# A change to a kernel

A Trainium2 kernel in raw Bass. Each change is traced through the code before it is run; then its result is given, and at the end why.

## The inputs

From the reference program:

~~~python
kernel_name = 'mk_prb_d1_jaxref_r4_5f0852'
~~~

The reference program's inputs, by name, type and shape:

~~~text
L0_attn_x: float32 [4, 512, 1024]
L0_attn_Wq: float32 [1024, 1024]
L0_attn_bq: float32 [1024]
L0_attn_Wk: float32 [1024, 1024]
L0_attn_bk: float32 [1024]
L0_attn_Wv: float32 [1024, 1024]
L0_attn_bv: float32 [1024]
L0_attn_Wo: float32 [1024, 1024]
L0_attn_bo: float32 [1024]
L0_ffn_gate_q: int32 [3584, 1024]
L0_ffn_gate_s: float32 [3584, 8]
L0_ffn_up_q: int32 [3584, 1024]
L0_ffn_up_s: float32 [3584, 8]
L0_ffn_down_q: int32 [1024, 3584]
L0_ffn_down_s: float32 [1024, 28]
~~~

## The kernel

This version passes the check below. Parts that the changes do not touch are left out, as marked.

~~~python
from contextlib import ExitStack
import numpy as np
import concourse.bass as bass
from concourse import mybir
F32 = mybir.dt.float32
F16 = mybir.dt.float16
I32 = mybir.dt.int32
ALU = mybir.AluOpType
ACT = mybir.ActivationFunctionType
AX_X = mybir.AxisListType.X
P = 128
HI, LO = 0, 1
BANK = 512
def build(nc, x_in, Wq, bq, Wk, bk, Wv, bv, Wo, bo, gate_q, gate_s, up_q, up_s, down_q, down_s, out):
    B, S, H = x_in.shape
    T = B * S
    KT = H // P
    DH = 32
    NH = H // DH
    TG = P // DH
    GROUPS = P // TG
    INTER = gate_q.shape[0]
    NI = INTER // P
    TT = T // P
    HALF = T // 2
    CHUNK = T // 4
    CT = CHUNK // P
    EPS = 1e-5
    THRESH = 0.001
    INV_SQRT_D = float(np.float32(1.0 / np.sqrt(DH)))
    W_SCALE = 64.0
    W_UNSCALE = 1.0 / W_SCALE
# ... lines 33 to 35 left out
    ctx_dram = nc.dram_tensor("ctx_scratch", [TT, P, 2, KT, P], F16).ap()
    xt_dram = nc.dram_tensor("xt_scratch", [TT, P, 2, KT, P], F16).ap()
    with ExitStack() as whole:
        def sem(name):
            return whole.enter_context(nc.semaphore(name))
        def sb(stack, name, shape, dt):
            return stack.enter_context(nc.sbuf_tensor(name, shape, dt))
        ident32 = sb(whole, "ident32", [P, P], F32)
        ident16 = sb(whole, "ident16", [P, P], F16)
        bias_o = sb(whole, "bias_o", [P, KT], F32)
        psum = whole.enter_context(nc.psum_tensor("banks", [P, 8, BANK], F32))
# ... lines 47 to 56 left out
                w_rows = sb(s1, "w_rows", [P, 4, H], F32)
            with ExitStack() as s2:
                turned = sb(s2, "turned", [P, 3, P * NH], F16)
                probs_t = sb(s2, "probs_t", [P, GROUPS * P], F16)
                stacks = sb(s2, "stacks", [P, 3, NH, 4 * DH], F16)
                s_c = sb(s2, "s_c", [P, GROUPS, DH], F32)
                p_c = sb(s2, "p_c", [P, GROUPS, DH], F32)
                p_stack = sb(s2, "p_stack", [P, GROUPS, 4, DH], F16)
                ctx_32 = sb(s2, "ctx_32", [P, KT, P], F32)
                ctx_parts = sb(s2, "ctx_parts", [P, 2, KT, P], F16)
        LOWER = 74 * 1024
# ... lines 68 to 97 left out
        w_turned = sem("w_turned")
        w_hi = sem("w_hi")
        w_lo = sem("w_lo")
# ... lines 101 to 108 left out
        xn_ready = sem("xn_ready")
        x_turned = sem("x_turned")
        x_hi = sem("x_hi")
        x_lo = sem("x_lo")
        xt_stored = sem("xt_stored")
        unit_done = sem("unit_done")
        unit_copied = sem("unit_copied")
        unit_hi = sem("unit_hi")
        unit_lo = sem("unit_lo")
        batch_done = sem("batch_done")
        batch_out = [sem("batch_out_act"), sem("batch_out_dve")]
        s_done = sem("s_done")
        s_out = sem("s_out")
        row_max = sem("row_max")
        shifted = sem("shifted")
        exp_done = sem("exp_done")
        mask_done = sem("mask_done")
        sum_done = sem("sum_done")
        recip_done = sem("recip_done")
        norm_done = sem("norm_done")
        p_hi = sem("p_hi")
        p_lo = sem("p_lo")
        pv_done = sem("pv_done")
# ... lines 132 to 159 left out
        tail_added = sem("tail_added")
        res_loaded = [sem(f"res_loaded{k}") for k in range(4)]
        y_stored = sem("y_stored")
        anchors = sem("anchors")
        def anchor(eng):
            eng.sem_inc(anchors, 1)
        block = whole.enter_context(nc.Block())
        GATE, UP, DOWN = 0, 1, 2
        Q, K, V = 0, 1, 2
        STEPS = [["T0"], ["T1"], ["T2"], ["T3"], ["T4"], ["T5"], ["T6", "T7"], ["S0"], ["S1"], ["S2"],
                 ["S3"], ["T8"], ["T9"], ["T10"], ["T11"], ["X"], [], [], [], ["T12"], ["T13", "V0"],
                 ["T14", "V1"], ["T15", "V2"], ["V3"]]
        QUARTERS = len(STEPS)
        STATS_AT, ROOT_AT, NORM_AT, SHIFT_AT, EXP_AT, MASK_AT, DIVIDE_AT, P_AT = 6, 8, 9, 10, 11, 12, 13, 15
        CONTEXT_AT = 2
        LAST_UNITS = (QUARTERS - 2) // 2
        def walk(eng, first, body):
            first()
            body(1)
            with eng.Fori(2, TT - 1) as i:
                body(i)
            body(TT - 1)
            body(TT)
        NEXT_NORM = 18
        def opening(weights, first_x, quarter, next_norm, next_x):
            for w in range(4):
                weights(w)
            first_x()
            for w in range(4, 3 * KT):
                weights(w)
                quarter(w - 4)
                if w == NEXT_NORM:
                    next_norm()
            next_x()
            for s in range(3 * KT - 4, 3 * KT):
                quarter(s)
        def steps_of(i, s):
            for name in STEPS[s]:
                kind, n = name[0], int(name[1:] or 0)
                if kind == "X":
                    if not isinstance(i, int) or i + 1 < TT:
                        yield kind, n
                else:
                    yield kind, n
        def wo_half(part, n2):
            n, k = n2 // 2, 4 * (n2 % 2)
            return wo_t[:, part, k:k + 4, n * P:(n + 1) * P]
        def wo_bank():
            return psum[:, 1, :].rearrange("p (k r) -> p k r", r=P)
        def output_bank(n):
            return n % 2 if n > KT else 0
        def projects(i):
            return not (isinstance(i, int) and i == TT)
        def wait_pos(eng, s, value):
            if not isinstance(value, int) or value > 0:
                eng.wait_ge(s, value)
        BATCH_BANK = 2
        def pair(n):
            return psum[:, 4 + 2 * n:6 + 2 * n, :].rearrange("p b c -> p (b c)")
        X_TURN = 4
        def turn_of(w):
            return w if w < X_TURN else w + 1
        def rows_landed(w):
            return 16 * (w // 4 + 1) + 48 * max(0, w // 4 + 1 - 2 * KT // 4)
        def weight_pair(w):
            n = (4, 6, 2)[turn_of(w) % 3]
            return psum[:, n:n + 2, :].rearrange("p b c -> p (b c)")
        def x_pair(i):
            return pair(1) if isinstance(i, int) and i < 2 else pair(0)
        def batch_bank(m):
            return psum[:, BATCH_BANK + m % 2, :].bitcast(F16)
        def s_pair(k):
            return k % 2
        def v_pair(k):
            return (k + 1) % 2
        def block_copies(j, k, rs, engine_copy, out_sem):
            src = pair(v_pair(k)).rearrange("p (g c) -> p g c", c=P)
            for r in rs:
                for h4 in range(TG):
                    s_ap = src[r * DH:(r + 1) * DH, :, r * DH:(r + 1) * DH]\
                        .rearrange("p g (a h) -> p h a g", h=TG)[:, h4, :, :]
                    d_ap = ctx_32[h4 * DH:(h4 + 1) * DH, :, :]\
                        .rearrange("p a (g r) -> p r a g", r=TG)[:, r, :, 8 * k:8 * k + 8]
                    last = engine_copy(d_ap, s_ap)
            last.then_inc(out_sem, 1)
        def unit_view(u):
            return unit32[:, u % 2, :].rearrange("p (h d) -> p h d", d=DH)
        def stack_view(u, part):
            mat, x0 = u // 2, (u % 2) * (NH // 2)
            places = ((0, 1) if part == HI else (2, 3)) if mat == 0 else ((0, 2) if part == HI else (1, 3))
            return [stacks[:, mat, x0:x0 + NH // 2, n * DH:(n + 1) * DH] for n in places]
        def batch_dest(eng, j, m):
            if m < 8:
                wait_pos(eng, s_done, j * 4)
            else:
                wait_pos(eng, pv_done, j * 4)
            if m >= 12:
                return probs_t[:, (m - 12) * 8 * P:(m - 11) * 8 * P]
            return turned[:, m // 4, :].rearrange("p (t x) -> p t x", x=NH)[:, :, 8 * (m % 4):8 * (m % 4) + 8]
        def batch_source(m):
            return batch_bank(m) if m >= 12 else batch_bank(m).rearrange("p (x t) -> p t x", t=P)
        FIRST_DOWN = 20
        EARLY = 16 - FIRST_DOWN // 2
        def downs(t, idx):
            if idx % 2:
                return
            if idx >= FIRST_DOWN and has_prev(t):
                yield 1, (idx - FIRST_DOWN) // 2
            if idx < FIRST_DOWN and not (isinstance(t, int) and t < 2):
                yield 2, EARLY + idx // 2
        def downs_before(t, idx):
            if idx > FIRST_DOWN:
                return 16 * (t - 1) + (idx - FIRST_DOWN + 1) // 2
            if isinstance(t, int) and t < 2:
                return 0
            return 16 * (t - 2) + (EARLY + (idx + 1) // 2)
        def adds_to(idx):
            return idx - 2 * (1 + idx // 16)
        def has_prev(t):
            return not (isinstance(t, int) and t == 0)
        def has_next(t):
            return not (isinstance(t, int) and t == NI - 1)
        OUT = -1
        LEAD = 11
        TAIL = [(NI - 2, d) for d in range(EARLY, 16)] + [(NI - 1, d) for d in range(LEAD)]
# ... lines 285 to 287 left out
        def by_pool(item):
            return item[1] % 3 == (1 if item[0] == OUT else 0)
        TAIL_FROM = 16 * (NI - 2) + EARLY
        TAIL_POOL = [item for item in TAIL if by_pool(item)]
        TAIL_FAST = [item for item in TAIL if not by_pool(item)]
        def made_by(items, half):
            return 1 + max(n for n, (t, d) in enumerate(items) if t == NI - 1 and d // 8 == half)
        TURN_UP, TURN_DOWN, TURN_GATE = 5, 11, 25
        AFTER_TURN = {(TURN_UP + 1) // 2 + EARLY, (TURN_DOWN + 1) // 2 + EARLY, (TURN_GATE + 1 - FIRST_DOWN) // 2}
        def halves_of(d):
            return (1, 0) if d in AFTER_TURN else (0, 1)
        CONV_DOWN, CONV_GATE, CONV_UP = 7, 21, 27
        LAST_USE = (30, 31, 29)
        def gu_pair(n):
            return psum[:, 2 * n:2 * n + 2, :].rearrange("p b c -> p (b c)")
        def turned_weights(mat, t):
            if mat == DOWN:
                return down_t[:, :, :, :].rearrange("p a k o -> p (a k o)")[:, bass.ds((t % 2) * KT * P, KT * P)]
            return gu_t[:, mat, :, :].rearrange("p k o -> p (k o)")
        h_flat = h_parts.rearrange("p a b c d -> p (a b c d)")
        def h_part(t, half, part):
            return h_flat[:, bass.ds((t % 2) * (4 * HALF) + (half * 2 + part) * HALF, HALF)]
        def tiles(eng, body):
            body(0)
            body(1)
            with eng.Fori(2, NI - 1) as t:
                body(t)
            body(NI - 1)
        @block.tensor
        def _(pe):
            mm, turn = nc.tensor.matmul, nc.tensor.transpose
            pe.wait_ge(const_ready, 2)
            def weights(w):
# ... lines 321 to 328 left out
                for k in range(KT):
                    last = turn(weight_pair(w)[:, k * P:(k + 1) * P], w_rows[:, w % 4, k * P:(k + 1) * P],
                                ident32[:])
                last.then_inc(w_turned, 1)
            def turn_x(i):
                pe.wait_ge(xn_ready, i + 1)
# ... lines 335 to 352 left out
                for k in ks:
                    for n, (wp, xp) in enumerate(((HI, HI), (LO, HI), (HI, LO))):
                        at = (i % 2) * (2 * KT * P) + (xp * KT + k) * P
                        last = mm(psum[:, u % 2, :], xt_tile[:, :, :].rearrange("p a b -> p (a b)")[:, bass.ds(at, P)],
                                  wt[:, u // 2, wp, k, (u % 2) * BANK:(u % 2 + 1) * BANK],
                                  start=(k == 0 and n == 0), stop=(k == KT - 1 and n == 2))
                if s % 4 == 3:
                    last.then_inc(unit_done, 1)
            def batch(j, m):
                if m < 12 and m % 4 == 0:
                    pe.wait_ge(unit_lo, j * 6 + (2 * (m // 4) + 2))
                if m >= 12:
                    pe.wait_ge(p_lo, j * 4 + (m - 12 + 1))
                wait_pos(pe, batch_out[m % 2], j * 8 + m // 2)
                for n in range(8):
                    x = 8 * (m % 4) + n
                    src = stacks[:, m // 4, x, :] if m < 12 else p_stack[:, x, :, :].rearrange("p a b -> p (a b)")
                    last = turn(batch_bank(m)[:, n * P:(n + 1) * P], src, ident16[:])
                last.then_inc(batch_done, 1)
            def scores(j, k):
                if k == 0:
                    pe.wait_ge(batch_out[0], j * 8 + 4)
                    pe.wait_ge(batch_out[1], j * 8 + 4)
                    wait_pos(pe, pv_out[0], j * 4)
                    wait_pos(pe, pv_out[1], j * 4)
                elif k >= 2:
                    pe.wait_ge(s_out, j * 4 + (k - 1))
                for n in range(8):
                    at = (8 * k + n) * P
                    last = mm(pair(s_pair(k))[:, n * P:(n + 1) * P], turned[:, Q, at:at + P],
                              turned[:, K, at:at + P], start=True, stop=True)
                last.then_inc(s_done, 1)
            def head_products(j, k):
                if k == 0:
                    pe.wait_ge(batch_out[0], j * 8 + 6)
                    pe.wait_ge(batch_out[1], j * 8 + 6)
                    pe.wait_ge(s_out, j * 4 + 4)
                elif k == 1:
                    if not isinstance(j, int):
                        pe.wait_ge(x_lo, j + 3)
                        pe.wait_ge(x_hi, j + 3)
                    else:
                        pe.wait_ge(x_lo, min(j + 3, TT))
                        pe.wait_ge(x_hi, min(j + 3, TT))
                else:
                    pe.wait_ge(pv_out[0], j * 4 + (k - 1))
                    pe.wait_ge(pv_out[1], j * 4 + (k - 1))
                pe.wait_ge(batch_out[k % 2], j * 8 + (6 + k // 2 + 1))
                for n in range(8):
                    at = (8 * k + n) * P
                    last = mm(pair(v_pair(k))[:, n * P:(n + 1) * P], turned[:, V, at:at + P],
                              probs_t[:, at:at + P], start=True, stop=True)
                last.then_inc(pv_done, 1)
            def first_quarter(s):
                pe.wait_ge(w_hi, 4 * (s // 4) + 4)
                pe.wait_ge(w_lo, 4 * (s // 4) + 4)
                project(0, s)
            def turn_wo(n2):
                n, half = n2 // 2, n2 % 2
                pe.wait_ge(wo_loaded[n % 2], 16 * (n // 2 + 1))
                if n2 == 0:
                    pe.wait_ge(unit_copied, TT * 6)
                else:
                    pe.wait_ge(wo_hi, n2)
                    pe.wait_ge(wo_lo, n2)
                for k in range(4):
                    last = turn(psum[:, 1, k * P:(k + 1) * P],
                                wo_rows[:, n % 2, (4 * half + k) * P:(4 * half + k + 1) * P], ident32[:])
                last.then_inc(wo_turned, 1)
            def output_unit(n, ks):
# ... lines 423 to 436 left out
                if ks[-1] == KT - 1:
                    last.then_inc(proj_done, 1)
            def tile_2(i):
                for s in range(QUARTERS):
                    if projects(i):
                        project(i, s)
                    else:
                        if s < 2 * KT:
                            turn_wo(s)
                        if s >= 2:
                            output_unit(s // 2 - 1, range(4 * (s % 2), 4 * (s % 2) + 4))
                    for kind, n in steps_of(i, s):
                        if kind == "X":
                            turn_x(i + 1)
                        elif kind == "T":
                            batch(i - 1, n)
                        elif kind == "S":
                            scores(i - 1, n)
                        else:
                            head_products(i - 1, n)
            walk(pe, lambda: opening(weights, lambda: turn_x(0), first_quarter, lambda: None,
                             lambda: turn_x(1)), tile_2)
            def turn_q(mat, t, downs_made):
                pe.wait_ge(q_conv[mat], t + 1)
                wait_pos(pe, down_copied, 2 * downs_made - 1)
                bank = psum[:, 6, :].bitcast(F16)
                for k in range(KT):
                    last = turn(bank[:, k * P:(k + 1) * P], q_16[:, mat, k * P:(k + 1) * P], ident16[:])
                last.then_inc(q_turned[mat], 1)
            for n in range(LAST_UNITS, 4 * KT):
                if n == 4 * KT - 1:
                    pe.wait_ge(pv_out[0], TT * 4)
                    pe.wait_ge(pv_out[1], TT * 4)
                    turn_q(GATE, 0, 0)
                    pe.wait_ge(q_ready[GATE], 1)
# ... lines 472 to 489 left out
            def down_operands(t, d):
                if d == 0:
                    pe.wait_ge(q_ready[DOWN], t + 1)
                if d % 8 == 0:
                    pe.wait_ge(h_lo, t * 2 + (d // 8 + 1))
            def down_half(bank, t, d, c):
                half, ho = d // 8, d % 8
                weights = down_t[:, :, :, :].rearrange("p a k o -> p (a k o)")
                for part in (HI, LO):
                    at = (t % 2) * (4 * HALF) + ((half * 2 + part) * HALF + c * BANK)
                    last = mm(psum[:, bank, :], weights[:, bass.ds((t % 2) * (KT * P) + ho * P, P)],
                              h_flat[:, bass.ds(at, BANK)], start=(part == HI), stop=(part == LO))
                return last
            def down(t, d, n, order, order_before, turned=None):
                down_operands(t, d)
                for c in order:
                    wait_pos(pe, down_copied, 2 * n + (order_before.index(c) - 1))
                    if c == 0 and turned:
                        pe.wait_ge(q_ready[turned[0]], turned[1])
                    down_half(6 + c, t, d, c).then_inc(down_done, 1)
            pe.wait_ge(proj_out, 4 * KT)
# ... lines 511 to 531 left out
            def turn_out(u, pair_at, done, halves):
                for k in range(KT):
                    last = turn(psum[:, pair_at + k // 4, (k % 4) * P:(k % 4 + 1) * P],
                                acc[:, u // 8, k, (u % 8) * P:(u % 8 + 1) * P], ident32[:])
                    if k == KT - 1 or (halves and k == KT // 2 - 1):
                        last.then_inc(done, 1)
# ... lines 538 to 562 left out
        def _(act):
            run = nc.scalar.activation
            def weights(w):
                act.wait_ge(w_turned, w + 1)
                run(wt[:, w // KT, HI, :, (w % KT) * P:(w % KT + 1) * P],
                    weight_pair(w).rearrange("p (k r) -> p k r", r=P), ACT.Copy,
                    scale=W_SCALE).then_inc(w_hi, 1)
            def root(i):
                act.wait_ge(ln_var, i + 1)
                run(ln_small[:, 3:4], ln_small[:, 2:3], ACT.Sqrt).then_inc(ln_std, 1)
            def x_part(i):
                act.wait_ge(x_turned, i + 1)
                wait_pos(act, xt_stored, i * 16 - 16)
                wait_pos(act, unit_done, i * 6 - 6)
                flat = xt_tile[:, :, :].rearrange("p a b -> p (a b)")
                run(flat[:, bass.ds((i % 2) * (2 * KT * P), KT * P)], x_pair(i), ACT.Copy).then_inc(x_hi, 1)
            def unit_part(i, u):
                act.wait_ge(unit_copied, i * 6 + (u + 1))
                if not isinstance(i, int) or i:
                    act.wait_ge(batch_done, i * 16 + (4 * (u // 2) - 12))
                dst, src = stack_view(u, HI), unit_view(u)
                for n in range(2):
                    last = run(dst[n], src, ACT.Copy)
                last.then_inc(unit_hi, 1)
            def batch_copy(j, m):
                act.wait_ge(batch_done, j * 16 + (m + 1))
                dst = batch_dest(act, j, m)
                run(dst, batch_source(m), ACT.Copy).then_inc(batch_out[0], 1)
            def scores_out(j, k):
                act.wait_ge(s_done, j * 4 + (k + 1))
                if k == 0:
                    wait_pos(act, mask_done, j)
                src = pair(s_pair(k)).rearrange("p (g c) -> p g c", c=P)
                for r in range(TG):
                    last = run(s_c[r * DH:(r + 1) * DH, 8 * k:8 * k + 8, :],
                               src[r * DH:(r + 1) * DH, :, r * DH:(r + 1) * DH], ACT.Copy, scale=INV_SQRT_D)
                last.then_inc(s_out, 1)
            def exponentials(j):
                act.wait_ge(shifted, j + 1)
                run(p_c[:], p_c[:], ACT.Exp).then_inc(exp_done, 1)
            def prob_hi(j, q):
                if q == 0:
                    act.wait_ge(norm_done, j + 1)
                wait_pos(act, batch_done, j * 16 + (q - 3))
                for n in range(2):
                    last = run(p_stack[:, 8 * q:8 * q + 8, n, :], p_c[:, 8 * q:8 * q + 8, :], ACT.Copy)
                last.then_inc(p_hi, 1)
            def context_hi(j):
                act.wait_ge(pv_out[0], j * 4 + 4)
                act.wait_ge(pv_out[1], j * 4 + 4)
                wait_pos(act, ctx_stored, j * 16)
                run(ctx_parts[:, HI, :, :], ctx_32[:], ACT.Copy).then_inc(ctx_hi, 1)
            def head_copies(j, k):
                act.wait_ge(pv_done, j * 4 + (k + 1))
                if k == 0:
                    wait_pos(act, ctx_lo, j)
                block_copies(j, k, (0, 1), lambda d, s: run(d, s, ACT.Copy), pv_out[0])
            def wo_part(n2):
                act.wait_ge(wo_turned, n2 + 1)
                if n2 == 0:
                    act.wait_ge(unit_done, 6 * TT)
                run(wo_half(HI, n2), wo_bank(), ACT.Copy, scale=W_SCALE).then_inc(wo_hi, 1)
            def output_out(n):
                c, ho = n // KT, n % KT
                act.wait_ge(proj_done, n + 1)
                run(acc[:, c // 2, ho, (c % 2) * CHUNK:(c % 2 + 1) * CHUNK], psum[:, output_bank(n), :], ACT.Identity,
                    bias=bias_o[:, ho:ho + 1], scale=W_UNSCALE).then_inc(proj_out, 1)
            def tile_2(i):
                for s in range(QUARTERS):
                    if s == CONTEXT_AT and not (isinstance(i, int) and i == 1):
                        context_hi(i - 2)
                    if not projects(i):
                        if s < 2 * KT:
                            wo_part(s)
                        if s > 2 and s % 2:
                            output_out(s // 2 - 1)
                    for kind, n in steps_of(i, s):
                        if kind == "X":
                            x_part(i + 1)
                        elif kind == "T" and n % 2 == 0:
                            batch_copy(i - 1, n)
                        elif kind == "S":
                            scores_out(i - 1, n)
                        elif kind == "V":
                            head_copies(i - 1, n)
                    if s == ROOT_AT and (not isinstance(i, int) or i + 1 < TT):
                        root(i + 1)
                    if s == EXP_AT:
                        exponentials(i - 1)
                    if s == P_AT:
                        for q in range(4):
                            prob_hi(i - 1, q)
                    if s % 4 == 3 and projects(i):
                        unit_part(i, s // 4)
                if not projects(i):
                    context_hi(i - 1)
            root(0)
            def first_quarter(s):
                if s % 4 == 0 and s:
                    unit_part(0, s // 4 - 1)
                if s == QUARTERS - 1:
                    unit_part(0, 5)
            walk(act, lambda: opening(weights, lambda: x_part(0), first_quarter, lambda: root(1),
                              lambda: x_part(1)), tile_2)
            def conv(mat, t):
                act.wait_ge(q_loaded[mat], t * 16 + 16)
                wait_pos(act, q_turned[mat], t)
                run(q_16[:, mat, :], q_raw[:, mat, :], ACT.Copy).then_inc(q_conv[mat], 1)
            def keep(mat, t):
                act.wait_ge(q_turned[mat], t + 1)
                if mat == GATE:
                    wait_pos(act, gu_done, t * 32 - 16)
                if mat == UP:
                    wait_pos(act, gu_done, t * 32)
                if mat == DOWN:
                    wait_pos(act, down_done, t * 32 - 32)
                run(turned_weights(mat, t), psum[:, 6, :].bitcast(F16), ACT.Copy)\
                    .then_inc(q_ready[mat], 1)
            act.wait_ge(xt_stored, 16 * TT)
            act.wait_ge(ctx_lo, TT)
            for n in range(LAST_UNITS, 4 * KT):
                if n == 4 * KT - 4:
# ... lines 685 to 691 left out
            def first_group(t, mat, half):
                acc_of, scale = (g_acc, gate_scale) if mat == GATE else (u_acc, up_scale)
                act.wait_ge(gu_done, t * 32 + (16 * mat + half + 1))
                if mat == UP:
                    wait_pos(act, h_done, t * 2 + (half - 1))
                else:
                    wait_pos(act, silu_done, t * 2 + (half - 1))
                anchor(act)
                run(acc_of[:, half, :], gu_pair((16 * mat + half) % 3), ACT.Copy,
                    scale=scale[:, :, :].rearrange("p t k -> p (t k)")[:, bass.ds(t * KT, 1)]).then_inc(gu_first, 1)
            def silu(t, half):
                act.wait_ge(gu_added, t * 28 + (12 + half + 1))
                wait_pos(act, h_lo, t * 2 + (half - 1))
                wait_pos(act, h_hi, t * 2 + (half - 1))
                run(h_sb[:, half, :], g_acc[:, half, :], ACT.Silu).then_inc(silu_done, 1)
            def hidden_hi(t, half):
                act.wait_ge(h_done, t * 2 + (half + 1))
                run(h_part(t, half, HI), h_sb[:, half, :], ACT.Copy).then_inc(h_hi, 1)
            def down_copy(t, d, n, order):
                scale = 1.0
                if not (isinstance(t, int) and t == OUT):
                    scale = down_scale[:, :, :].rearrange("p h t -> p (h t)")[:, bass.ds(t + (d % 8) * NI, 1)]
                act.wait_ge(down_added, n + 1)
                buffer = (n if isinstance(n, int) else d) % 2
                for m, c in enumerate(order):
                    act.wait_ge(down_done, 2 * n + (m + 1))
                    anchor(act)
                    run(down_tmp[:, buffer, c * BANK:(c + 1) * BANK], psum[:, 6 + c, :], ACT.Copy, scale=scale)\
                        .then_inc(down_copied, 1)
# ... lines 721 to 750 left out
        def _(dve):
            v = nc.vector
            def layer_stats(i):
                dve.wait_ge(x_loaded, i * 16 + 16)
                for c in range(2):
                    v.bn_stats(stats[:, c, :], x_tile[:, c * 512:(c + 1) * 512]).then_inc(ln_stats, 1)
                dve.wait_ge(ln_stats, i * 2 + 2)
                anchor(dve)
                v.bn_aggr(ln_small[:, 0:2], stats[:, :, :]).then_inc(ln_mv, 1)
                dve.wait_ge(ln_mv, i + 1)
                v.tensor_scalar(ln_small[:, 2:3], ln_small[:, 1:2], EPS, None, ALU.add).then_inc(ln_var, 1)
            def layer_norm(i):
                dve.wait_ge(ln_std, i + 1)
                v.reciprocal(ln_small[:, 4:5], ln_small[:, 3:4]).then_inc(ln_rstd, 1)
                dve.wait_ge(ln_rstd, i + 1)
                v.tensor_scalar(x_tile[:], x_tile[:], ln_small[:, 0:1], ln_small[:, 4:5],
                                ALU.subtract, ALU.mult).then_inc(xn_ready, 1)
            def x_part(i):
                flat = xt_tile[:, :, :].rearrange("p a b -> p (a b)")
                dve.wait_ge(x_hi, i + 1)
                v.tensor_tensor(flat[:, bass.ds((i % 2) * (2 * KT * P) + KT * P, KT * P)], x_pair(i),
                                flat[:, bass.ds((i % 2) * (2 * KT * P), KT * P)], ALU.subtract).then_inc(x_lo, 1)
            def weights(w):
                at = slice((w % KT) * P, (w % KT + 1) * P)
                dve.wait_ge(w_hi, w + 1)
                v.scalar_tensor_tensor(out=wt[:, w // KT, LO, :, at],
                                       in0=weight_pair(w).rearrange("p (k r) -> p k r", r=P), scalar=W_SCALE,
                                       in1=wt[:, w // KT, HI, :, at], op0=ALU.mult,
                                       op1=ALU.subtract).then_inc(w_lo, 1)
            def unit_copy(i, u):
                dve.wait_ge(unit_done, i * 6 + (u + 1))
                wait_pos(dve, unit_lo, i * 6 + (u - 1))
                v.scalar_tensor_tensor(out=unit32[:, u % 2, :], in0=psum[:, u % 2, :], scalar=W_UNSCALE,
                                       in1=bias_qkv[:, u // 2, (u % 2) * BANK:(u % 2 + 1) * BANK],
                                       op0=ALU.mult, op1=ALU.add).then_inc(unit_copied, 1)
            def batch_copy(j, m):
                dve.wait_ge(batch_done, j * 16 + (m + 1))
                dst = batch_dest(dve, j, m)
                v.tensor_copy(dst, batch_source(m)).then_inc(batch_out[1], 1)
            def over_heads(ap):
                return ap.rearrange("p (g a) -> p g a", a=1).broadcast_to((P, GROUPS, DH))
            def softmax_shift(j):
                dve.wait_ge(s_out, j * 4 + 4)
                v.tensor_reduce(sums[:, 0, :], s_c[:], AX_X, ALU.max).then_inc(row_max, 1)
                dve.wait_ge(row_max, j + 1)
                wait_pos(dve, p_lo, j * 4)
                v.tensor_tensor(p_c[:], s_c[:], over_heads(sums[:, 0, :]), ALU.subtract).then_inc(shifted, 1)
            def softmax_mask(j):
                dve.wait_ge(exp_done, j + 1)
                v.scalar_tensor_tensor(out=p_c[:], in0=s_c[:], scalar=THRESH, in1=p_c[:],
                                       op0=ALU.is_gt, op1=ALU.mult).then_inc(mask_done, 1)
                dve.wait_ge(mask_done, j + 1)
                v.tensor_reduce(sums[:, 1, :], p_c[:], AX_X, ALU.add).then_inc(sum_done, 1)
            def softmax_divide(j):
                dve.wait_ge(sum_done, j + 1)
                v.reciprocal(sums[:, 2, :], sums[:, 1, :]).then_inc(recip_done, 1)
                dve.wait_ge(recip_done, j + 1)
                v.tensor_tensor(p_c[:], p_c[:], over_heads(sums[:, 2, :]), ALU.mult).then_inc(norm_done, 1)
            def head_copies(j, k):
                dve.wait_ge(pv_done, j * 4 + (k + 1))
                if k == 0:
                    wait_pos(dve, ctx_lo, j)
                block_copies(j, k, (2, 3), lambda d, s: v.tensor_copy(d, s), pv_out[1])
            def wo_part(n2):
                dve.wait_ge(wo_hi, n2 + 1)
                v.scalar_tensor_tensor(out=wo_half(LO, n2), in0=wo_bank(), scalar=W_SCALE, in1=wo_half(HI, n2),
                                       op0=ALU.mult, op1=ALU.subtract).then_inc(wo_lo, 1)
            def tile_2(i):
                more = not isinstance(i, int) or i + 1 < TT
                for s in range(QUARTERS):
                    if s % 4 == 3 and projects(i):
                        unit_copy(i, s // 4)
                    if not projects(i) and s < 2 * KT:
                        wo_part(s)
                    for kind, n in steps_of(i, s):
                        if kind == "X":
                            x_part(i + 1)
                        elif kind == "T" and n % 2:
                            batch_copy(i - 1, n)
                        elif kind == "V":
                            head_copies(i - 1, n)
                    if s == STATS_AT and more:
                        layer_stats(i + 1)
                    if s == NORM_AT and more:
                        layer_norm(i + 1)
                    if s == SHIFT_AT:
                        softmax_shift(i - 1)
                    if s == MASK_AT:
                        softmax_mask(i - 1)
                    if s == DIVIDE_AT:
                        softmax_divide(i - 1)
            layer_stats(0)
            layer_norm(0)
            def first_quarter(s):
                if s == 4:
                    dve.wait_ge(bias_loaded, 4 * 16)
                    dve.wait_ge(bias_turned, 1)
                if s % 4 == 0 and s:
                    unit_copy(0, s // 4 - 1)
                if s == QUARTERS - 1:
                    unit_copy(0, 5)
            def next_norm():
                layer_stats(1)
                layer_norm(1)
# ... lines 855 to 870 left out
            def hidden(t, half):
                dve.wait_ge(silu_done, t * 2 + (half + 1))
                dve.wait_ge(gu_added, t * 28 + (26 + half + 1))
                v.tensor_tensor(h_sb[:, half, :], h_sb[:, half, :], u_acc[:, half, :], ALU.mult).then_inc(h_done, 1)
            def hidden_lo(t, half):
                dve.wait_ge(h_hi, t * 2 + (half + 1))
                v.tensor_tensor(h_part(t, half, LO), h_sb[:, half, :], h_part(t, half, HI), ALU.subtract)\
                    .then_inc(h_lo, 1)
            def tile(t):
                if has_prev(t):
                    hidden(t - 1, 0)
                    hidden(t - 1, 1)
                for idx in range(32):
                    if idx // 2 % 8:
                        add_group(t, idx)
                    if idx in (16, 17) and has_prev(t):
                        hidden_lo(t - 1, idx - 16)
# ... lines 888 to 906 left out
        def _(pool):
            g = nc.gpsimd
            g.memset(ident32[:], 0.0).then_inc(const_mem, 1)
            g.memset(ident16[:], 0.0).then_inc(const_mem, 1)
            pool.wait_ge(const_mem, 2)
            for m in (ident32, ident16):
# ... lines 913 to 915 left out
            g.tensor_copy(bias_qkv[:, 2, :].rearrange("p (d h) -> p d h", h=NH),
                          unit32[:, :, :].rearrange("p a n -> p (a n)").rearrange("p (h d) -> p d h", d=DH))\
                .then_inc(bias_turned, 1)
            def lo_part(dst, src, hi):
                return g.tensor_tensor(dst, src, hi, ALU.subtract)
            def unit_part(i, u):
                pool.wait_ge(unit_hi, i * 6 + (u + 1))
                src, hi = unit_view(u), stack_view(u, HI)
                for n in range(2):
                    last = lo_part(stack_view(u, LO)[n], src, hi[n])
                last.then_inc(unit_lo, 1)
            def prob_lo(j, q):
                pool.wait_ge(p_hi, j * 4 + (q + 1))
                at = slice(8 * q, 8 * q + 8)
                for n in range(2):
                    last = lo_part(p_stack[:, at, 2 + n, :], p_c[:, at, :], p_stack[:, at, n, :])
                last.then_inc(p_lo, 1)
            def context_lo(j):
                pool.wait_ge(ctx_hi, j + 1)
                lo_part(ctx_parts[:, LO, :, :], ctx_32[:], ctx_parts[:, HI, :, :]).then_inc(ctx_lo, 1)
            def tile_2(i):
                for s in range(QUARTERS):
                    if s == P_AT:
                        for q in range(4):
                            prob_lo(i - 1, q)
                    if s % 4 == 3 and projects(i):
                        unit_part(i, s // 4)
                context_lo(i - 1)
            def first_units():
                for u in range(6):
                    unit_part(0, u)
            walk(pool, first_units, tile_2)
            pool.sem_inc(down_added, 2)
            def add_down(at, half, ho):
                pool.wait_ge(down_copied, at * 2 + 2)
                pool.wait_ge(down_added, at + 1)
                buffer = (at if isinstance(at, int) else 8 * half + ho) % 2
                g.tensor_tensor(acc[:, half, ho, :], acc[:, half, ho, :], down_tmp[:, buffer, :],
                                ALU.add).then_inc(down_added, 1)
# ... lines 955 to 959 left out
            for n, (t, d) in enumerate(TAIL_POOL):
                at = TAIL_FROM + n
                if t == OUT:
                    pool.wait_ge(down_copied, at * 2 + 2)
                    pool.wait_ge(res_loaded[d // 4], 16)
                    g.tensor_tensor(x_res[:, d, :], x_res[:, d, :], down_tmp[:, at % 2, :], ALU.add)\
# ... lines 966 to 969 left out
        def _(sp):
            sp.dma_start(x_tile[:], x_rows[0:P, :]).then_inc(x_loaded, 16)
            def load_w(w):
                if w >= 4:
                    sp.wait_ge(w_turned, w - 3)
                if w < 2 * KT:
                    sp.dma_start(w_rows[:, w % 4, :], (Wq, Wk)[w // KT][(w % KT) * P:(w % KT + 1) * P, :])\
                        .then_inc(w_loaded[w % 4], 16)
                else:
                    by_dim = Wv.rearrange("(h d) k -> d h k", d=DH)
                    for n in range(TG):
                        sp.dma_start(w_rows[n * NH:(n + 1) * NH, w % 4, :], by_dim[(w % KT) * TG + n, :, :])\
                            .then_inc(w_loaded[w % 4], 16)
            def load_x(i):
                sp.wait_ge(x_turned, i)
                sp.dma_start(x_tile[:], x_rows[bass.ds(i * P, P), :]).then_inc(x_loaded, 16)
            def store_xt(i):
                sp.wait_ge(x_lo, i + 1)
                anchor(sp)
                src = xt_tile[:, :, :].rearrange("p a b -> p (a b)")[:, bass.ds((i % 2) * (2 * KT * P), 2 * KT * P)]
                sp.dma_start(xt_dram.rearrange("t p a k c -> t p (a k c)")[bass.ds(i, 1), :, :]
                             .rearrange("t p c -> (t p) c"), src).then_inc(xt_stored, 16)
            for w in range(8):
                load_w(w)
# ... lines 994 to 996 left out
            sp.dma_start(bias_o[:], bo.rearrange("(g p) -> p g", p=P),
                         allow_slow_non_contiguous=True).then_inc(bias_loaded, 16)
            for w in range(8, 3 * KT):
                load_w(w)
                if w == 12:
                    store_xt(0)
                    load_x(1)
            def store_context(j):
                sp.wait_ge(ctx_lo, j + 1)
                anchor(sp)
                sp.dma_start(ctx_dram.rearrange("t p a k c -> t p (a k c)")[bass.ds(j, 1), :, :]
                             .rearrange("t p c -> (t p) c"),
                             ctx_parts[:, :, :, :].rearrange("p a k c -> p (a k c)")).then_inc(ctx_stored, 16)
            def load_context(c):
                sp.dma_start(ctx_t[c % 2].rearrange("p t a k c -> p t (a k c)"),
                             ctx_dram[c * CT:(c + 1) * CT].rearrange("t p a k c -> p t (a k c)"))\
                    .then_inc(ctx_loaded[c % 2], 16)
            def load_wo(n):
                if n >= 2:
                    sp.wait_ge(wo_turned, 2 * (n - 1))
                sp.dma_start(wo_rows[:, n % 2, :], Wo[n * P:(n + 1) * P, :]).then_inc(wo_loaded[n % 2], 16)
            def tile_2(i):
                if not isinstance(i, int) or i + 1 < TT:
                    load_x(i + 1)
                    store_xt(i + 1)
                if not projects(i):
                    for n in range(2, KT):
                        load_wo(n)
                    sp.wait_ge(unit_done, 6 * TT)
                    load_context(1)
                if isinstance(i, int) and i == TT - 1:
                    sp.wait_ge(unit_done, 6 * (TT - 1) + 2)
                    load_wo(0)
                    load_wo(1)
                    sp.wait_ge(ctx_stored, 16 * 2 * CT)
                    load_context(0)
                store_context(i - 1)
            walk(sp, lambda: store_xt(1), tile_2)
            sp.wait_ge(ctx_stored, 16 * TT)
            sp.wait_ge(xt_stored, 16 * TT)
            sp.wait_ge(pv_done, 4 * TT)
            for dst, s_in in ((gate_scale, gate_s), (up_scale, up_s)):
                sp.dma_start(dst[:], s_in.rearrange("(t p) g -> p t g", p=P)).then_inc(scales_loaded, 16)
            sp.dma_start(down_scale[:], down_s.rearrange("(h p) t -> p h t", p=P)).then_inc(scales_loaded, 16)
            for c in range(4):
                if c < 2:
                    sp.wait_ge(proj_done, KT * (c + 1))
# ... lines 1044 to 1048 left out
            def load_q(mat, t):
                wait_pos(sp, q_conv[mat], t)
                anchor(sp)
                if mat == DOWN:
                    sp.dma_start(q_raw[:, DOWN, :].rearrange("p (h i) -> p h i", i=P),
                                 down_q[:, bass.ds(t * P, P)].rearrange("(h p) i -> p h i", p=P))\
                        .then_inc(q_loaded[mat], 16)
                else:
                    src = gate_q if mat == GATE else up_q
                    sp.dma_start(q_raw[:, mat, :], src[bass.ds(t * P, P), :]).then_inc(q_loaded[mat], 16)
            for mat in (GATE, UP, DOWN):
                load_q(mat, 0)
# ... lines 1061 to 1068 left out
            for u in range(TT):
# ... lines 1070 to 1073 left out
                sp.dma_start(out_rows[u * P:(u + 1) * P, :], x_res[:, u, :]).then_inc(y_stored, 16)
            sp.wait_ge(y_stored, 16 * TT)
_INS = ["L0_attn_x", "L0_attn_Wq", "L0_attn_bq", "L0_attn_Wk", "L0_attn_bk", "L0_attn_Wv", "L0_attn_bv",
        "L0_attn_Wo", "L0_attn_bo", "L0_ffn_gate_q", "L0_ffn_gate_s", "L0_ffn_up_q", "L0_ffn_up_s",
        "L0_ffn_down_q", "L0_ffn_down_s"]
_OUTS = [((4, 512, 1024), "float32")]
def kernel(**inputs):
# ... lines 1081 to 1086 left out
    for name in _INS:
        a = _np.ascontiguousarray(inputs[name])
        arrays[f"in_{name}_dram"] = a
        args.append(nc.dram_tensor(f"in_{name}_dram", a.shape, _mybir.dt.from_np(a.dtype), kind="ExternalInput").ap())
    for i, (shape, dtype) in enumerate(_OUTS):
        dt = _mybir.dt.from_np(_np.dtype(dtype))
        args.append(nc.dram_tensor(f"out_{i}_dram", shape, dt, kind="ExternalOutput").ap())
# ... lines 1094 to 1098 left out
~~~

## The check

Each version is built for the chip and then run in the instruction-level simulator with its race detector on. The run must end, and the outputs must be finite and agree with the reference within bounds. A version can fail by a data race, a semaphore race, a deadlock, NaN or inf, wrong values, a read of memory that it has not written, or a refusal by the build. The simulator fills memory that was never written with NaN and refuses most reads of bytes that still belong to an earlier tile.

## Change 1, to the kernel above

~~~diff
--- before.py
+++ after.py
@@ -115,6 +115,8 @@
         unit_copied = sem("unit_copied")
         unit_hi = sem("unit_hi")
         unit_lo = sem("unit_lo")
+        k_turned = sem("k_turned")
+        p_turned = [sem(f"p_turned{k}") for k in range(4)]
         batch_done = sem("batch_done")
         batch_out = [sem("batch_out_act"), sem("batch_out_dve")]
         s_done = sem("s_done")
@@ -166,11 +168,10 @@
         block = whole.enter_context(nc.Block())
         GATE, UP, DOWN = 0, 1, 2
         Q, K, V = 0, 1, 2
-        STEPS = [["T0"], ["T1"], ["T2"], ["T3"], ["T4"], ["T5"], ["T6", "T7"], ["S0"], ["S1"], ["S2"],
-                 ["S3"], ["T8"], ["T9"], ["T10"], ["T11"], ["X"], [], [], [], ["T12"], ["T13", "V0"],
-                 ["T14", "V1"], ["T15", "V2"], ["V3"]]
+        STEPS = [["T0"], ["T1"], ["T2"], ["T3"], [], ["S0"], ["S1"], ["S2"], ["S3"], ["T4"], ["T5"], ["T6"],
+                 ["T7"], [], ["X"], [], [], [], [], ["V0"], ["V1"], ["V2"], ["V3"], []]
         QUARTERS = len(STEPS)
-        STATS_AT, ROOT_AT, NORM_AT, SHIFT_AT, EXP_AT, MASK_AT, DIVIDE_AT, P_AT = 6, 8, 9, 10, 11, 12, 13, 15
+        STATS_AT, ROOT_AT, NORM_AT, SHIFT_AT, EXP_AT, MASK_AT, DIVIDE_AT, P_AT = 4, 6, 7, 8, 9, 10, 11, 13
         CONTEXT_AT = 2
         LAST_UNITS = (QUARTERS - 2) // 2
         def walk(eng, first, body):
@@ -248,16 +249,18 @@
             mat, x0 = u // 2, (u % 2) * (NH // 2)
             places = ((0, 1) if part == HI else (2, 3)) if mat == 0 else ((0, 2) if part == HI else (1, 3))
             return [stacks[:, mat, x0:x0 + NH // 2, n * DH:(n + 1) * DH] for n in places]
+        k_turns = turned[:, K, :].rearrange("p (x t) -> p x t", t=P)
+        def batch_matrix(m):
+            return Q if m < 4 else V
         def batch_dest(eng, j, m):
-            if m < 8:
+            if batch_matrix(m) == Q:
                 wait_pos(eng, s_done, j * 4)
             else:
                 wait_pos(eng, pv_done, j * 4)
-            if m >= 12:
-                return probs_t[:, (m - 12) * 8 * P:(m - 11) * 8 * P]
-            return turned[:, m // 4, :].rearrange("p (t x) -> p t x", x=NH)[:, :, 8 * (m % 4):8 * (m % 4) + 8]
+            return turned[:, batch_matrix(m), :].rearrange("p (t x) -> p t x", x=NH)\
+                [:, :, 8 * (m % 4):8 * (m % 4) + 8]
         def batch_source(m):
-            return batch_bank(m) if m >= 12 else batch_bank(m).rearrange("p (x t) -> p t x", t=P)
+            return batch_bank(m).rearrange("p (x t) -> p t x", t=P)
         FIRST_DOWN = 20
         EARLY = 16 - FIRST_DOWN // 2
         def downs(t, idx):
@@ -359,20 +362,18 @@
                 if s % 4 == 3:
                     last.then_inc(unit_done, 1)
             def batch(j, m):
-                if m < 12 and m % 4 == 0:
-                    pe.wait_ge(unit_lo, j * 6 + (2 * (m // 4) + 2))
-                if m >= 12:
-                    pe.wait_ge(p_lo, j * 4 + (m - 12 + 1))
-                wait_pos(pe, batch_out[m % 2], j * 8 + m // 2)
+                mat = batch_matrix(m)
+                if m % 4 == 0:
+                    pe.wait_ge(unit_lo, j * 6 + (2 * mat + 2))
+                wait_pos(pe, batch_out[m % 2], j * 4 + m // 2)
                 for n in range(8):
-                    x = 8 * (m % 4) + n
-                    src = stacks[:, m // 4, x, :] if m < 12 else p_stack[:, x, :, :].rearrange("p a b -> p (a b)")
-                    last = turn(batch_bank(m)[:, n * P:(n + 1) * P], src, ident16[:])
+                    last = turn(batch_bank(m)[:, n * P:(n + 1) * P], stacks[:, mat, 8 * (m % 4) + n, :], ident16[:])
                 last.then_inc(batch_done, 1)
             def scores(j, k):
                 if k == 0:
-                    pe.wait_ge(batch_out[0], j * 8 + 4)
-                    pe.wait_ge(batch_out[1], j * 8 + 4)
+                    pe.wait_ge(batch_out[0], j * 4 + 2)
+                    pe.wait_ge(batch_out[1], j * 4 + 2)
+                    pe.wait_ge(k_turned, j * 16 + 16)
                     wait_pos(pe, pv_out[0], j * 4)
                     wait_pos(pe, pv_out[1], j * 4)
                 elif k >= 2:
@@ -380,12 +381,12 @@
                 for n in range(8):
                     at = (8 * k + n) * P
                     last = mm(pair(s_pair(k))[:, n * P:(n + 1) * P], turned[:, Q, at:at + P],
-                              turned[:, K, at:at + P], start=True, stop=True)
+                              k_turns[:, :, TG * (8 * k + n):TG * (8 * k + n + 1)], start=True, stop=True)
                 last.then_inc(s_done, 1)
             def head_products(j, k):
                 if k == 0:
-                    pe.wait_ge(batch_out[0], j * 8 + 6)
-                    pe.wait_ge(batch_out[1], j * 8 + 6)
+                    pe.wait_ge(batch_out[0], j * 4 + 4)
+                    pe.wait_ge(batch_out[1], j * 4 + 4)
                     pe.wait_ge(s_out, j * 4 + 4)
                 elif k == 1:
                     if not isinstance(j, int):
@@ -397,7 +398,7 @@
                 else:
                     pe.wait_ge(pv_out[0], j * 4 + (k - 1))
                     pe.wait_ge(pv_out[1], j * 4 + (k - 1))
-                pe.wait_ge(batch_out[k % 2], j * 8 + (6 + k // 2 + 1))
+                pe.wait_ge(p_turned[k], j * 16 + 16)
                 for n in range(8):
                     at = (8 * k + n) * P
                     last = mm(pair(v_pair(k))[:, n * P:(n + 1) * P], turned[:, V, at:at + P],
@@ -578,24 +579,26 @@
                 run(flat[:, bass.ds((i % 2) * (2 * KT * P), KT * P)], x_pair(i), ACT.Copy).then_inc(x_hi, 1)
             def unit_part(i, u):
                 act.wait_ge(unit_copied, i * 6 + (u + 1))
-                if not isinstance(i, int) or i:
-                    act.wait_ge(batch_done, i * 16 + (4 * (u // 2) - 12))
+                if u // 2 == K:
+                    wait_pos(act, k_turned, i * 16)
+                elif not isinstance(i, int) or i:
+                    act.wait_ge(batch_done, i * 8 + (2 * (u // 2) - 4))
                 dst, src = stack_view(u, HI), unit_view(u)
                 for n in range(2):
                     last = run(dst[n], src, ACT.Copy)
                 last.then_inc(unit_hi, 1)
             def batch_copy(j, m):
-                act.wait_ge(batch_done, j * 16 + (m + 1))
+                act.wait_ge(batch_done, j * 8 + (m + 1))
                 dst = batch_dest(act, j, m)
                 run(dst, batch_source(m), ACT.Copy).then_inc(batch_out[0], 1)
             def scores_out(j, k):
                 act.wait_ge(s_done, j * 4 + (k + 1))
                 if k == 0:
                     wait_pos(act, mask_done, j)
-                src = pair(s_pair(k)).rearrange("p (g c) -> p g c", c=P)
+                src = pair(s_pair(k)).rearrange("p (g h r) -> p g r h", r=TG, h=NH)
                 for r in range(TG):
                     last = run(s_c[r * DH:(r + 1) * DH, 8 * k:8 * k + 8, :],
-                               src[r * DH:(r + 1) * DH, :, r * DH:(r + 1) * DH], ACT.Copy, scale=INV_SQRT_D)
+                               src[r * DH:(r + 1) * DH, :, r, :], ACT.Copy, scale=INV_SQRT_D)
                 last.then_inc(s_out, 1)
             def exponentials(j):
                 act.wait_ge(shifted, j + 1)
@@ -603,7 +606,7 @@
             def prob_hi(j, q):
                 if q == 0:
                     act.wait_ge(norm_done, j + 1)
-                wait_pos(act, batch_done, j * 16 + (q - 3))
+                wait_pos(act, p_turned[q], j * 16)
                 for n in range(2):
                     last = run(p_stack[:, 8 * q:8 * q + 8, n, :], p_c[:, 8 * q:8 * q + 8, :], ACT.Copy)
                 last.then_inc(p_hi, 1)
@@ -784,7 +787,7 @@
                                        in1=bias_qkv[:, u // 2, (u % 2) * BANK:(u % 2 + 1) * BANK],
                                        op0=ALU.mult, op1=ALU.add).then_inc(unit_copied, 1)
             def batch_copy(j, m):
-                dve.wait_ge(batch_done, j * 16 + (m + 1))
+                dve.wait_ge(batch_done, j * 8 + (m + 1))
                 dst = batch_dest(dve, j, m)
                 v.tensor_copy(dst, batch_source(m)).then_inc(batch_out[1], 1)
             def over_heads(ap):
@@ -1007,6 +1010,22 @@
                 sp.dma_start(ctx_dram.rearrange("t p a k c -> t p (a k c)")[bass.ds(j, 1), :, :]
                              .rearrange("t p c -> (t p) c"),
                              ctx_parts[:, :, :, :].rearrange("p a k c -> p (a k c)")).then_inc(ctx_stored, 16)
+            def turn_k(i):
+                sp.wait_ge(unit_lo, i * 6 + (2 * K + 2))
+                anchor(sp)
+                wait_pos(sp, s_done, i * 4)
+                sp.dma_start_transpose(k_turns, stacks[:, K, :, :].rearrange("p x c -> p (x c)"))\
+                    .then_inc(k_turned, 16)
+            def turn_probs(j, q):
+                sp.wait_ge(p_lo, j * 4 + (q + 1))
+                if q == 0:
+                    anchor(sp)
+                    wait_pos(sp, pv_done, j * 4)
+                anchor(sp)
+                at = slice(8 * q, 8 * q + 8)
+                sp.dma_start_transpose(probs_t[:, :].rearrange("p (g c) -> p g c", c=P)[:, at, :],
+                                       p_stack[:, at, :, :].rearrange("p g n h -> p (g n h)"))\
+                    .then_inc(p_turned[q], 16)
             def load_context(c):
                 sp.dma_start(ctx_t[c % 2].rearrange("p t a k c -> p t (a k c)"),
                              ctx_dram[c * CT:(c + 1) * CT].rearrange("t p a k c -> p t (a k c)"))\
@@ -1018,7 +1037,14 @@
             def tile_2(i):
                 if not isinstance(i, int) or i + 1 < TT:
                     load_x(i + 1)
+                if not isinstance(i, int) or i > 1:
+                    store_context(i - 2)
+                if not isinstance(i, int) or i + 1 < TT:
                     store_xt(i + 1)
+                for q in range(4):
+                    turn_probs(i - 1, q)
+                if projects(i):
+                    turn_k(i)
                 if not projects(i):
                     for n in range(2, KT):
                         load_wo(n)
@@ -1030,8 +1056,11 @@
                     load_wo(1)
                     sp.wait_ge(ctx_stored, 16 * 2 * CT)
                     load_context(0)
-                store_context(i - 1)
-            walk(sp, lambda: store_xt(1), tile_2)
+            def first_tile():
+                turn_k(0)
+                store_xt(1)
+            walk(sp, first_tile, tile_2)
+            store_context(TT - 1)
             sp.wait_ge(ctx_stored, 16 * TT)
             sp.wait_ge(xt_stored, 16 * TT)
             sp.wait_ge(pv_done, 4 * TT)
~~~

### Trace

**Step 1: the hunks in order.**
- New semaphores `k_turned` and `p_turned[0..3]`.
- `STEPS` keeps T0 to T7, S0 to S3, V0 to V3 and X, and drops T8 to T15. The step constants move two earlier.
- `k_turns` views `turned[:, K]` as (x t). `batch_matrix` maps m<4 to Q, otherwise V.
- `batch` counts 8 per tile and `batch_out` 4 per engine.
- `scores` reads `k_turns`. `head_products` waits on `p_turned[k]`.
- `unit_part` and `prob_hi` on ACT wait on the DMA semaphores. `scores_out` reads a (g h r) layout.
- SP gains `turn_k` and `turn_probs`. `store_context` moves to i-2, and `first_tile` and a final `store_context(TT - 1)` are added.

**Step 2: sizes.** T is 2048, so TT = 16. H = 1024 gives KT = 8 and NH = 32. P = 128 and DH = 32 give TG = 4 and GROUPS = 32. `walk` runs body(1), a loop over 2..14, body(15) and body(16).

**Step 3: are the transposes legal and of the right layout?** Source `stacks[:, K]` is [128, 4096] F16, and the destination `k_turns` is [128, 32, 128] F16 in SBUF. `turn_probs` moves [128, 8*128] into [128, 8, 128]. The Trainium skill asks for a HWDGE issuer, a 2-byte dtype, partitions in multiples of 16 and an SBUF destination, and all of these hold. Two transposing streams would corrupt each other, but every transpose here is issued from SP, so there is one stream. How the builder's `dma_start_transpose` treats the 3-D destination is not printed; block-wise turning matches the shapes.

**Step 4: do the scores keep their meaning?** The stationary Q columns at group g are (t, x), so row r*32+x belongs to token 4g+r. The moving slice `k_turns[:, :, 4g:4g+4]` has 32 by 4 columns in (h r) order. `scores_out` rearranges to "p g r h" and takes `[r*32:(r+1)*32, :, r, :]`, which is same-token scores over h. That closes.

**Step 5: can the K buffers race?** `turn_k(i)` writes K after `s_done >= 4i`, so scores(i-1) have read it. It reads the stack after `unit_lo >= 6i+4`, which covers units 2 and 3. `unit_part(i, 2)` on ACT rewrites the stack after `k_turned >= 16i`, meaning `turn_k(i-1)` is complete. Scores(j) wait for `k_turned >= 16j+16`. Since `turn_k(i)` issues only after scores that waited for the earlier full count, two increments of this semaphore are never in flight together. That closes.

**Step 6: the probability buffers.** `turn_probs(j, q)` waits `p_lo >= 4j+q+1`, and at q=0 `pv_done >= 4j`, so `probs_t` has been read. The later q follow on the same queue. `prob_hi(j, q)` waits `p_turned[q] >= 16j` before rewriting `p_stack`. `head_products(j, k)` waits for 16j+16 on its own semaphore. No hole here.

**Step 7: Q and V counts.** For u in 0, 1 ACT waits `batch_done >= 8i-4`: the four Q batches of tile i-1 make 8(i-1)+4, which is equal. For u in 4, 5 it waits 8i, all eight. `batch` reuses a bank after `batch_out >= 4j + m//2`: at m=2, j=1 that is 5, the four of tile 0 plus m=0. Correct.

**Step 8: does SP progress in the first and middle tiles?** `first_tile` runs `turn_k(0)`, released by unit 3 of the opening, then `store_xt(1)`. In tile 1, `load_x(2)` needs `x_turned >= 2`, from the opening. `store_xt(2)` needs x_part at step 14. `turn_probs(0, q)` needs Pool's step 13. `turn_k(1)` needs unit 3 at step 15. PE needs `p_turned` only at step 19 and tile 1's K only in tile 2. In tile 7, `store_context(5)` needs context_hi(5) at ACT step 2 of that tile, and context_lo(5) at the end of Pool's tile 6. No cycle in either trip. In tile 15, `load_wo(0)`, `load_wo(1)` and `load_context(0)` come after the transposes. The latter's 128 is covered, as stores up to 13 have been issued.

**Step 9: the last tile, i = 16. Does anything on PE need a load queued behind `turn_probs`?** SP's list for this trip is `store_context(14)`, `turn_probs(15, 0..3)`, and only then `for n in range(2, KT): load_wo(n)`. In the version before, nothing of the probabilities stood in front of these loads.

PE at steps 0 to 3 turns n = 0 and 1, loaded in tile 15. At step 4 `turn_wo(4)` has n = 2 and executes `pe.wait_ge(wo_loaded[n % 2], 16 * (n // 2 + 1))`, so `wo_loaded[0] >= 32`. Only `load_wo(0)` has added 16; the second 16 comes from `load_wo(2)`.

SP reaches `load_wo(2)` after `sp.wait_ge(p_lo, j * 4 + (q + 1))` with j = 15, that is p_lo >= 61 to 64. `p_lo` 61 comes from Pool's `prob_lo(15, 0)`, which waits `p_hi >= 61`. ACT's `prob_hi(15, 0)` sits at `s == P_AT`, 13.

On ACT, `wo_part(4)` at step 4 comes earlier and waits `wo_turned >= 5`, which PE's blocked `turn_wo(4)` would give. PE also has `scores(15, 0)` at step 5, behind the blocked step 4, so the scores that probabilities 15 are made from do not exist either.

**Step 10: can something break the ring?** `load_wo` is called only in tile 15 for 0 and 1 and in tile 16 for 2 to 7. The omitted SP lines 994 to 996 precede the definition, and the ones from 1044 onwards follow `walk`, so SP cannot reach them. Each wait is in its engine's own program stream, so no later work can pass it. The ring is PE step 4, SP `load_wo(2)`, SP `turn_probs(15, 0)`, Pool `prob_lo`, ACT step 13, ACT `wo_part(4)`, and PE step 4 again. It does not depend on timing.

**Step 11: the moved context store.** `context_hi(j)` waits `ctx_stored >= 16j`, so stores are chained. `store_context(14)` in tile 16 needs ACT step 2, which precedes the block at step 4. The final store after `walk` would be fine if reached.

**Step 12: ranking.** The forecast is a hang in tile 16 on every schedule, because the Wo loads stand behind probability transposes that themselves need PE past the Wo turn. The remaining doubt is an earlier refusal of the transpose operands by the builder or an unseen wait in `turn_x`; nothing printed supports either.

Verdict before the run: it deadlocks (chance of passing: 3 in 100).

### Result

The version failed with a data race.

~~~text
RaceCondition: Single-core race (core 0)
WRITE(turned) without proper synchronization with prior op READ(w_rows) which is PE instruction #293, but this WRITE is only synchronized with PE instructions through #272. The current op is SDMA packets on HWDGE queue of SP (qSPDynamicHW) engines 0,1,2,3,4,5,6,7,8,9,10,11,12,13,14,15 (#55 on engine 0).
Prior Instruction I-452 :  PE Matmult wait:S[w_lo]>=20 out=[dt.float32@banks_set+1024:[[4096, 128], [1, 128]]] in=[dt.float32@ident32_set:[[128, 128], [1, 128]], dt.float32@w_rows_set+2048:[[4096, 128], [1, 128]]] start_tensor_calc=True stop_tensor_calc=True is_transpose=True tile_size=(128, 128) tile_position=(0, 0) 
Current Instruction I-7564 :  SP DmaTransposeAnt out=[dt.float16@turned_set+4096:[[12288, 128], [128, 32], [1, 128]]] in=[dt.float16@stacks_set+4096:[[12288, 128], [1, 4096]]] tile_src_rows=16 tile_src_cols=128  update:S[k_turned]+=16
~~~

## Trying a fix

The WRITE is I-7564, the k_turned transpose of `turn_k(0)`; the unordered READ is I-452, PE #293, a turn reading `w_rows`. Slot 2, output bank 2 and `w_lo>=20` match `weights(22)`. `turned` in s2 evidently shares bytes with `w_rows` in s1. `turn_k(0)` waits for `unit_lo >= 4`, quarters through 15; PE then still turns weights 20 to 23. SP's last `load_w` waits only for `w_turned >= 20`. The added `turn_k(0)` call lacked the remaining count. It must wait for `w_turned >= 3 * KT`, 24; later calls follow it. Step 9's ring is real too: in trip 16 `load_wo(2)` stands behind `turn_probs(15, 0)`, so the Wo loads must precede the probability transposes. Reordering SP breaks it without moving PE work.

~~~diff
--- before.py
+++ after.py
@@ -1042,8 +1042,4 @@
                 if not isinstance(i, int) or i + 1 < TT:
                     store_xt(i + 1)
-                for q in range(4):
-                    turn_probs(i - 1, q)
-                if projects(i):
-                    turn_k(i)
                 if not projects(i):
                     for n in range(2, KT):
@@ -1051,4 +1047,8 @@
                     sp.wait_ge(unit_done, 6 * TT)
                     load_context(1)
+                for q in range(4):
+                    turn_probs(i - 1, q)
+                if projects(i):
+                    turn_k(i)
                 if isinstance(i, int) and i == TT - 1:
                     sp.wait_ge(unit_done, 6 * (TT - 1) + 2)
@@ -1058,4 +1058,5 @@
                     load_context(0)
             def first_tile():
+                sp.wait_ge(w_turned, 3 * KT)
                 turn_k(0)
                 store_xt(1)
~~~

Count 24 covers every `w_rows` turn, and all weight loads are issued before it, so SP cannot block PE there. In trip 16 `load_wo(7)` needs `wo_turned >= 12`, reached at PE step 11; the transposes then precede V0 at step 19. `load_context(1)` keeps its `unit_done` wait and is needed only about step 18. The remaining risk is an alias or a count in left-out lines, or the transpose's result; the printed waits close. Chance of passing: 80 in 100.

The patched version passed the check.

The pass confirms the two changes together; neither was tested alone, and the patched version was not run on a chip. The wait is a cure. It gives up K's first transpose alongside the last weight turns. In trip 16 the reordering also puts `load_context(1)` ahead of the transposes, which the ring did not need.

After quarter 15 PE does turn weights 20 to 23, but ACT's `weights(20)` orders turn 20 before `turn_k(0)`, so only 21 to 23 were unordered. The forecast's "about step 18" rests on left-out lines.

## Why change 1 failed

Bytes of a closed stack may be rewritten only after the last reads and writes of those same bytes made under it; the rule comes from the code and the message. The message shows the overlap for weight 22's slot alone; which other slots K's bytes cover rests on left-out lines. Before change 1, `batch_copy` wrote K first, after a `batch_done` that PE gives in tile 1, behind all weight turns. The Trainium skill's PSUM page says matmuls complete in program order, so count 24 covers every turn.

A chip could be harmed too: K data may replace Wv rows not yet turned, or a late Wv load may overwrite K.

The trace in hindsight. Step 5 checked the K buffer only against earlier tiles of itself and ended "That closes". Step 8 noted "`turn_k(0)`, released by unit 3 of the opening" and asked only about progress. Both assumed that those bytes had no earlier user.

The indentation of `s1` and `s2`, `opening`'s order of `weights(w)` before `quarter(w - 4)`, ACT's unit 3 in `first_quarter(16)` behind `weights(20)`, and 16 + 4 = 20 < 23 would have shown that the turns of weights 21 to 23 were not ordered.

The hang of steps 9 and 10 follows from the code, but no run showed it, since the race came first. The patched version has the loads ahead of the transposes and so lacks that ring. Step 12 ranked the hang first and so misjudged which fault is met earlier.

To carry over. When a change gives a buffer a new or earlier first writer, find which closed allocation stack held those bytes. Check that the new writer's first-trip waits cover the last reads and writes there, as well as the steady-state reuse.
